# A change to a kernel

A Trainium2 kernel in Tile for eight cores. Each change is traced through the code before it is run; then its result is given, and at the end why.

## The inputs

From the reference program:

~~~python
kernel_name = 'mk_sandwich_d1_jaxref_r8_8caa69'
~~~

The reference program's inputs, by name, type and shape, before any split over the cores:

~~~text
L0_attn_x: bfloat16 [16, 256, 128]
L0_attn_fw_in_w: bfloat16 [512, 128]
L0_attn_fw_conv_w: bfloat16 [256, 1, 4]
L0_attn_fw_conv_b: bfloat16 [256]
L0_attn_fw_xproj_w: bfloat16 [40, 256]
L0_attn_fw_dt_w: bfloat16 [256, 8]
L0_attn_fw_dt_b: bfloat16 [256]
L0_attn_fw_Alog: bfloat16 [256, 16]
L0_attn_fw_Dp: bfloat16 [256]
L0_attn_fw_out_w: bfloat16 [128, 256]
L0_attn_bw_in_w: bfloat16 [512, 128]
L0_attn_bw_conv_w: bfloat16 [256, 1, 4]
L0_attn_bw_conv_b: bfloat16 [256]
L0_attn_bw_xproj_w: bfloat16 [40, 256]
L0_attn_bw_dt_w: bfloat16 [256, 8]
L0_attn_bw_dt_b: bfloat16 [256]
L0_attn_bw_Alog: bfloat16 [256, 16]
L0_attn_bw_Dp: bfloat16 [256]
L0_attn_bw_out_w: bfloat16 [128, 256]
L0_attn_proj_w: bfloat16 [128, 256]
L0_attn_proj_b: bfloat16 [128]
L0_attn_ln_w: bfloat16 [128]
L0_attn_ln_b: bfloat16 [128]
L0_ffn_w1_w: bfloat16 [512, 128]
L0_ffn_w1_s: bfloat16 [512]
L0_ffn_w2_w: bfloat16 [512, 128]
L0_ffn_w2_s: bfloat16 [512]
L0_ffn_h1_w: bfloat16 [512, 512]
L0_ffn_h1_s: bfloat16 [512]
L0_ffn_h2_w: bfloat16 [512, 512]
L0_ffn_h2_s: bfloat16 [512]
L0_ffn_w3_w: bfloat16 [128, 512]
L0_ffn_w3_s: bfloat16 [128]
~~~

## The kernel

This version passes the check below. Lines that stand in the diff are not repeated here, as marked.

~~~python
import numpy as np
import concourse.bass as bass
from concourse import mybir
AF = mybir.ActivationFunctionType
ALU = mybir.AluOpType
BF = mybir.dt.bfloat16
F32 = mybir.dt.float32
EPS = 1e-5
def input_shard_spec():
    return {"L0_attn_x": (("core_a", "core_b", "hbm"), None, None)}
def kernel(tc, ins, outs):
    from contextlib import ExitStack
    with ExitStack() as es:
        es.enter_context(tc.manual_schedule(engines={mybir.EngineType.Activation, mybir.EngineType.DVE, mybir.EngineType.Pool, mybir.EngineType.PE}))
        body(tc, ins, outs, es)
def body(tc, ins, outs, es):
    nc = tc.nc
    out = outs[0]
    V, S, G, T = nc.vector, nc.scalar, nc.gpsimd, nc.tensor
    A = lambda k: ins["L0_attn_" + k]
    W = lambda k: ins["L0_ffn_" + k]
    DIRS = ("fw", "bw")
    cp = es.enter_context(tc.sbuf_pool(name="cst", bufs=1))
    wp = es.enter_context(tc.sbuf_pool(name="wrk", bufs=2))
    pp = es.enter_context(tc.psum_pool(name="ps", bufs=2))
    dp = es.enter_context(tc.tile_pool(name="dr", bufs=1, space=bass.MemoryType.DRAM))
    def ct(shape, dt, name):
        return cp.tile(shape, dt, name=name)
    x = ct([128, 2, 2, 128], BF, "x")
    ident = ct([128, 128], BF, "ident")
    inw, convw, cvec, alog, xpw, dtw, outw = {}, {}, {}, {}, {}, {}, {}
    for d in DIRS:
        inw[d] = ct([128, 4, 128], BF, "inw" + d)
        convw[d] = ct([128, 2, 4], BF, "convw" + d)
        cvec[d] = ct([128, 3, 2], BF, "cvec" + d)
        xpw[d] = ct([40, 256], BF, "xpw" + d)
        dtw[d] = ct([128, 2, 8], BF, "dtw" + d)
        alog[d] = ct([128, 2, 16], BF, "alog" + d)
        outw[d] = ct([128, 256], BF, "outw" + d)
    def ld(eng, dst, src):
        eng.dma_start(out=dst, in_=src)
    def load(d, what, eng=None):
        eng = eng or nc.sync
        if what == "convw":
            ld(eng, convw[d][:], A(d + "_conv_w")[:, :, :].rearrange("(h p) o k -> p h (o k)", p=128))
        elif what == "inw":
            ld(eng, inw[d][:], A(d + "_in_w")[:, :].rearrange("(b p) i -> p b i", p=128))
        elif what == "alog":
            ld(eng, alog[d][:], A(d + "_Alog")[:, :].rearrange("(h p) n -> p h n", p=128))
        elif what == "xpw":
            ld(eng, xpw[d][:], A(d + "_xproj_w")[:, :])
        elif what == "dtw":
            ld(eng, dtw[d][:], A(d + "_dt_w")[:, :].rearrange("(h p) r -> p h r", p=128))
        else:
            for j, nm in enumerate(("_conv_b", "_dt_b", "_Dp")):
                ld(eng, cvec[d][:, j, :], A(d + nm)[:].rearrange("(h p) -> p h", p=128))
    spm = tc.manual_schedule(engines={mybir.EngineType.SP})
    spm.__enter__()
    load("fw", "convw", nc.scalar)
    load("fw", "inw", nc.scalar)
    ld(nc.sync, x[:, 0], A("x")[0, :, :].rearrange("(p t) d -> p t d", t=2))
    ld(nc.sync, x[:, 1], A("x")[1, :, :].rearrange("(t p) d -> p t d", t=2))
    load("fw", "alog")
    load("fw", "xpw")
    load("fw", "dtw")
    load("fw", "cvec")
    load("bw", "convw")
    load("bw", "inw")
    load("bw", "xpw")
    load("bw", "dtw")
    load("bw", "cvec")
    load("bw", "alog")
    one = ct([128, 1], F32, "one")
    junk = ct([128, 1], F32, "junk")
    wz = ct([128, 256], F32, "wz")
    mhalf = ct([128, 4], F32, "mhalf")
    ones1 = ct([1, 128], BF, "ones1")
    xT = ct([128, 2, 262], BF, "xT")
    Ebw = ct([128, 4, 128, 16], BF, "Ebw")
# ... lines 80 to 87 stand in the diff
    V.memset(xT[:, :, 0:3], 0.0)
    V.memset(xT[:, :, 259:262], 0.0)
    V.memset(ones1[:], 1.0)
    V.memset(Ebw[:, 0], 0.0)
    wzb = wz[:].bitcast(BF)
    S.activation(junk[:], one[:], AF.Exp)
    G.memset(ident[:], 0.0)
    G.affine_select(out=ident[:], in_=ident[:], compare_op=ALU.not_equal, fill=1.0, base=0,
                    pattern=[[-1, 128]], channel_multiplier=1)
    G.tensor_copy(mask[:], ident[:].unsqueeze(2).broadcast_to([128, 128, 4]))
    for a in dA:
        G.memset(a[:, :, 0:1], 0.0)
    def warm(k, n=512, tag="y"):
        for _ in range(k):
            pj = pp.tile([128, 512], F32, name="pj", tag=tag)
            T.matmul(pj[:, :n], lhsT=wzb[:, :128], rhs=wzb[:, :n], start=True, stop=True)
    def rstd_of(mv, k, nm):
        ve = wp.tile([128, k], F32, name="ve", tag="ve")
        V.tensor_scalar_add(ve[:], mv[:, :, 1], EPS)
        rs = wp.tile([128, k], F32, name="rs", tag="rs" + nm)
        G.tensor_tensor(rs[:], ve[:], mhalf[:, :k], ALU.pow)
        return rs
    def stats(srcs, nm):
        k = len(srcs)
        mv = wp.tile([128, k, 2], F32, name="mv", tag="mv" + nm)
        for i, s_ in enumerate(srcs):
            st = wp.tile([128, 6], F32, name="st", tag="st", bufs=4)
            V.bn_stats(st[:], s_)
            V.bn_aggr(mv[:, i, :], st[:])
        return mv, rstd_of(mv, k, nm)
    def tok(s, t):
        return slice(t, 256, 2) if s == 0 else slice(t * 128, (t + 1) * 128)
    cvf, negA, WK, WZ, xpT, WcT, dks = {}, {}, {}, {}, {}, {}, {}
    def prep_a(d):
        na = ct([128, 2, 16], F32, "na" + d)
        S.activation(na[:], alog[d][:], AF.Exp)
        negA[d] = ct([128, 2, 16], F32, "negA" + d)
        G.tensor_scalar(negA[d][:], na[:], -1.0, 0.0, ALU.mult, ALU.add)
    def prep_c(d):
        cvf[d] = ct([128, 3, 2], F32, "cvf" + d)
        G.tensor_copy(cvf[d][:], cvec[d][:])
    def prep_dk(d, h, eng):
        dk = wp.tile([128, 4, 128], BF, name="dk", tag="dk")
        eng.tensor_tensor(dk[:], ident[:].unsqueeze(1).broadcast_to([128, 4, 128]),
                          convw[d][:, h, :].unsqueeze(2).broadcast_to([128, 4, 128]), ALU.mult)
        dks[d, h] = dk
    def prep_w(d, h, evac, tag):
        if d not in WK:
            WK[d] = ct([128, 2, 4, 128], BF, "WK" + d)
# ... lines 137 to 159 stand in the diff
        evac(WZ[d][:], pz[:])
    u, zs, delta, Cb, duT = {}, {}, {}, {}, {}
    def conv(d, h, tag):
        pu = pp.tile([128, 2, 256], F32, name="pu", tag=tag)
        for k in range(4):
            o = k if d == "fw" else 6 - k
            T.matmul(pu[:], lhsT=WK[d][:, h, k, :], rhs=xT[:, :, o:o + 256], start=(k == 0), stop=(k == 3))
        return pu
    def usilu(d, h, pu):
        u[d, h] = ct([128, 2, 256], BF, f"u{d}{h}")
        S.activation(u[d, h][:], pu[:], AF.Silu, bias=cvf[d][:, 0, h:h + 1])
    def zproj(d, h, tag):
        pz = pp.tile([128, 2, 256], F32, name="pzp", tag=tag)
        T.matmul(pz[:], lhsT=WZ[d][:, h, :], rhs=xT[:, :, 3:259], start=True, stop=True)
        return pz
    def zsilu(d, h, pz):
        zs[d, h] = ct([128, 2, 256], BF, f"zs{d}{h}")
        S.activation(zs[d, h][:], pz[:], AF.Silu)
    def bproj(d, tag):
        pb = pp.tile([128, 4, 16], F32, name="pb", tag=tag)
        for i in range(4):
            s, t = divmod(i, 2)
            for h in range(2):
                T.matmul(pb[:, i, :], lhsT=u[d, h][:, s, t * 128:(t + 1) * 128], rhs=xpT[d][:, h, 8:24], start=(h == 0), stop=(h == 1))
        bt = ct([128, 4, 16], BF, "bt" + d)
        V.tensor_copy(bt[:], pb[:])
        return bt
    def cproj(d, evac):
        pc = pp.tile([128, 512], F32, name="pC", tag="m")
        for h in range(2):
            T.matmul(pc[:16, :], lhsT=xpT[d][:, h, 24:40], rhs=u[d, h][:], start=(h == 0), stop=(h == 1))
        cs = ct([16, 512], BF, "cs" + d)
        evac(cs[:], pc[:16, :])
        cd = dp.tile([16, 512], BF, name="cd" + d)
        nc.sync.dma_start(out=cd[:], in_=cs[:])
        Cb[d] = ct([128, 16, 512], BF, "Cb" + d)
        return cd
    def cload(d, cd, q):
        nc.sync.dma_start(out=Cb[d][:, q * 4:q * 4 + 4, :], in_=cd[q * 4:q * 4 + 4, :].unsqueeze(0).broadcast_to([128, 4, 512]))
    def ediag(bt):
        ed = Ed[:]
        nc.sync.dma_start(out=bass.AP(ed.tensor, ed.offset, [[2064, 128], [128 * 2048, 4], [1, 16]]), in_=bt[:])
    def dproj(d, h, tag):
        pd = pp.tile([128, 512], F32, name="pd", tag=tag)
        for h2 in range(2):
            T.matmul(pd[:], lhsT=WcT[d][:, h2, h * 128:(h + 1) * 128], rhs=u[d, h2][:], start=(h2 == 0), stop=(h2 == 1))
        return pd
# ... lines 207 to 216 stand in the diff
        duT[d, h] = ct([128, 4, 128], BF, f"duT{d}{h}")
        evac(duT[d, h][:], pt[:])
    DpD = {}
    def prep_dp(d):
        DpD[d] = ct([128, 2, 128], BF, "DpD" + d)
        for h in range(2):
            G.tensor_scalar(DpD[d][:, h, :], ident[:], cvf[d][:, 2, h:h + 1], 0.0, ALU.mult, ALU.add)
    def table(f):
        S.activation(junk[:], one[:], f)
    VC, SC = V.tensor_copy, S.copy
    warm(6)
    prep_dk("fw", 0, G)
    prep_dk("fw", 1, V)
    ms = [stats([x[:, s, t, :] for t in range(2)], "l1") for s in range(2)]
    prep_a("fw")
    prep_w("fw", 0, SC, "dbu")
    prep_w("fw", 1, SC, "dbu")
    table(AF.Silu)
    prep_c("fw")
    pus = [pp.tile([128, 2, 256], F32, name="pu", tag="dbu") for h in range(2)]
    def ln1(s):
        mv, rs = ms[s]
        pT = pp.tile([128, 2, 128], BF, name="pT", tag="m")
        for t in range(2):
            xn = wp.tile([128, 128], BF, name="xn", tag="xn", bufs=4)
            V.tensor_scalar(xn[:], x[:, s, t, :], mv[:, t, 0:1], rs[:, t:t + 1], ALU.subtract, ALU.mult)
            T.transpose(pT[:, t, :], xn[:], ident[:])
        for t in range(1 if s == 0 else 0):
            VC(xT[:, s, 3:259].rearrange("i (p t) -> i t p", t=2), pT[:])
        if s == 1:
            VC(xT[:, s, 3:259], pT[:].rearrange("i t p -> i (t p)"))
    def conv_s(d, s):
        for h in range(2):
            for k in range(4):
# ... lines 251 to 264 stand in the diff
    prep_dk("bw", 1, G)
    prep_c("bw")
# ... lines 267 to 277 stand in the diff
    for i in range(4):
        nc.sync.dma_start(out=Ed2[i], in_=Ebw[:, 0, :64, :].rearrange("p l n -> p (l n)"))
    cdf = cproj("fw", VC)
    cload("fw", cdf, 0)
# ... lines 282 to 297 stand in the diff
    projw = ct([128, 256], BF, "projw")
    ld(nc.sync, projw[:], A("proj_w")[:, :])
    projb = ct([1, 128], BF, "projb")
    ld(nc.sync, projb[:], A("proj_b")[:].unsqueeze(0))
    lnwb = ct([128, 2, 128], BF, "lnwb")
    ld(nc.sync, lnwb[:, 0, :], A("ln_w")[:].unsqueeze(0).broadcast_to([128, 128]))
    ld(nc.sync, lnwb[:, 1, :], A("ln_b")[:].unsqueeze(0).broadcast_to([128, 128]))
    w12 = ct([128, 2, 4, 128], BF, "w12")
    h12 = wp.tile([128, 2, 4, 512], BF, name="h12", tag="big", bufs=1)
    w3 = ct([128, 512], BF, "w3")
    sv = ct([128, 4, 4], BF, "sv")
    s3 = ct([128, 1], BF, "s3")
    for j, nm in enumerate(("w1", "w2")):
        ld(nc.sync, w12[:, j], W(nm + "_w")[:, :].rearrange("(b p) i -> p b i", p=128))
    for j, nm in enumerate(("h1", "h2")):
        ld(nc.sync, h12[:, j], W(nm + "_w")[:, :].rearrange("(b p) i -> p b i", p=128))
    ld(nc.sync, w3[:], W("w3_w")[:, :])
    for j, nm in enumerate(("w1", "w2", "h1", "h2")):
        ld(nc.sync, sv[:, j, :], W(nm + "_s")[:].rearrange("(b p) -> p b", p=128))
    ld(nc.sync, s3[:], W("w3_s")[:].unsqueeze(1))
    spm.__exit__(None, None, None)
    prT = ct([128, 2, 128], BF, "prT")
    prS = ct([128, 128], BF, "prS")
    Wo = {}
    svf = ct([128, 4, 4], F32, "svf")
    w12T = ct([128, 2, 4, 128], BF, "w12T")
    h12T = ct([128, 2, 4, 512], BF, "h12T")
    w3T = ct([128, 4, 128], BF, "w3T")
    def wt(p4, dst, nm):
        p = pp.tile([128, 4, 128], BF, name="p" + nm, tag="m")
        for b, src in enumerate(p4):
            T.transpose(p[:, b, :], src, ident[:])
        S.copy(dst, p[:, :len(p4), :])
    def prep_pr():
        wt([projw[:, i * 128:(i + 1) * 128] for i in range(2)], prT[:], "pr")
        G.tensor_add(prS[:], prT[:, 0, :], prT[:, 1, :])
    def prep_o(i):
        d = DIRS[i]
        pw = pp.tile([128, 2, 128], F32, name="pwo", tag="m")
        for h in range(2):
            T.matmul(pw[:, h, :], lhsT=outw[d][:, h * 128:(h + 1) * 128], rhs=prT[:, i, :], start=True, stop=True)
        Wo[d] = ct([128, 2, 128], BF, "Wo" + d)
        S.copy(Wo[d][:], pw[:])
    def prep_s():
        G.tensor_copy(svf[:], sv[:])
        G.tensor_scalar(svf[:, 0, :], svf[:, 0, :], 0.5, 0.0, ALU.mult, ALU.add)
        G.tensor_tensor(svf[:, 1, :], svf[:, 1, :], svf[:, 0, :], ALU.mult)
        s3f = ct([128, 1], F32, "s3f")
        G.tensor_copy(s3f[:], s3[:])
        G.tensor_scalar(w3[:], w3[:], s3f[:], 0.0, ALU.mult, ALU.add)
        for b in range(4):
            G.tensor_scalar(w12[:, 1, b, :], w12[:, 1, b, :], svf[:, 1, b:b + 1], 0.0, ALU.mult, ALU.add)
    def ffn_w(i):
        if i < 2:
            wt([w12[:, i, b, :] for b in range(4)], w12T[:, i], "w12")
        elif i < 10:
            j, kb = divmod(i - 2, 4)
            wt([h12[:, j, b, kb * 128:(kb + 1) * 128] for b in range(4)], h12T[:, j, kb, :].rearrange("p (b o) -> p b o", b=4), "h12")
        else:
# ... lines 357 to 369 stand in the diff
            if chunks[i - NB][0] == "fw":
# ... lines 371 to 376 stand in the diff
            pb = pp.tile([128, 2, 2, 256], F32, name="pbu", tag="dbu")
            n0 = c * 2
            for s in range(2):
                for t in range(2):
                    e = Efw[:, n0 // 4, s * 2 + t, :, n0 % 4:n0 % 4 + 2] if n0 < 8 else Efw2[:, s * 2 + t, :, n0 - 8:n0 - 6]
# ... lines 382 to 387 stand in the diff
                n = c * 4 + n2 * 2
                for t in range(2):
                    T.matmul(pb[:, n2 * 2:n2 * 2 + 2, t * 128:(t + 1) * 128], lhsT=duT[d, h][:, s * 2 + t, :],
# ... lines 391 to 619 stand in the diff
    dbu(0)
# ... lines 621 to 657 stand in the diff
~~~

## The check

Each version is built for the chip and then run in the instruction-level simulator with its race detector on. The run must end, and the outputs must be finite and agree with the reference within bounds. A version can fail by a data race, a semaphore race, a deadlock, NaN or inf, wrong values, a read of memory that it has not written, or a refusal by the build. The simulator fills memory that was never written with NaN and refuses most reads of bytes that still belong to an earlier tile. Tile gives a tile its slot at its first write; tiles of one tag take their slots in the order in which the code first writes them, while other ready work may be reordered; a deadlock over slots is found when the kernel is built.

## Change 1, to the kernel above

~~~diff
--- before.py
+++ after.py
@@ -80,8 +80,9 @@
     Ed = dp.tile([4, 128, 2048], BF, name="Ed")
     Ed2 = dp.tile([4, 128, 1024], BF, name="Ed2")
     mask = ct([128, 128, 4], BF, "mask")
-    NB = 7
-    dA = [ct([128, 4, 256], F32, f"dA{i}") for i in range(NB)]
+    NB = 8
+    dAt = [ct([128, 2, 4, 256], F32, f"dA{i}") for i in range(4)]
+    dA = [dAt[i // 2][:, i % 2] for i in range(NB)]
     V.memset(one[:], 1.0)
     V.memset(wz[:], 0.0)
     V.memset(mhalf[:], -0.5)
@@ -137,23 +138,23 @@
         pw = pp.tile([128, 4, 128], F32, name="pw", tag=tag)
         T.matmul(pw[:], lhsT=inw[d][:, h, :], rhs=dks[d, h][:], start=True, stop=True)
         evac(WK[d][:, h], pw[:])
-    def prep_x(d):
-        pz = pp.tile([128, 128 + 512], BF, name="pz", tag="m")
+    def prep_x(d, e1, e2, tag="m"):
+        pz = pp.tile([128, 128 + 512], BF, name="pz", tag=tag)
         for h in range(2):
             T.transpose(pz[:8, 128 + h * 128:256 + h * 128], dtw[d][:, h, :], ident[:])
         for h in range(2):
             T.transpose(pz[:, h * 40:h * 40 + 40], xpw[d][:, h * 128:(h + 1) * 128], ident[:40, :40])
         dtT = ct([8, 256], BF, "dtT" + d)
-        V.tensor_copy(dtT[:], pz[:8, 128:384])
+        e1(dtT[:], pz[:8, 128:384])
         xpT[d] = ct([128, 2, 40], BF, "xpT" + d)
-        V.tensor_copy(xpT[d][:], pz[:, 0:80].rearrange("p (h c) -> p h c", h=2))
-        pc = pp.tile([128, 2, 256], F32, name="pc", tag="m")
+        e2(xpT[d][:], pz[:, 0:80].rearrange("p (h c) -> p h c", h=2))
+        pc = pp.tile([128, 2, 256], F32, name="pc", tag=tag)
         for h in range(2):
             T.matmul(pc[:, h, :], lhsT=xpw[d][0:8, h * 128:(h + 1) * 128], rhs=dtT[:], start=True, stop=True)
         WcT[d] = ct([128, 2, 256], BF, "WcT" + d)
         return pc
-    def prep_z(d, evac):
-        pz = pp.tile([128, 2, 128], BF, name="pzz", tag="m")
+    def prep_z(d, evac, tag="m"):
+        pz = pp.tile([128, 2, 128], BF, name="pzz", tag=tag)
         for h in range(2):
             T.transpose(pz[:, h, :], inw[d][:, 2 + h, :], ident[:])
         WZ[d] = ct([128, 2, 128], BF, "WZ" + d)
@@ -207,10 +208,12 @@
     def dsoft(d, h, pd):
         delta[d, h] = ct([128, 2, 256], F32, f"delta{d}{h}")
         S.activation(delta[d, h][:].rearrange("p s l -> p (s l)"), pd[:], AF.Softplus, bias=cvf[d][:, 1, h:h + 1])
-    def dus(d, h, evac):
+    def du_mul(d, h):
         du = wp.tile([128, 2, 256], BF, name="du", tag="du", bufs=2)
         V.tensor_mul(du[:], delta[d, h][:], u[d, h][:])
-        pt = pp.tile([128, 4, 128], BF, name="pt", tag="m")
+        return du
+    def du_tr(d, h, du, evac, tag):
+        pt = pp.tile([128, 4, 128], BF, name="pt", tag=tag)
         for i in range(4):
             s, t = divmod(i, 2)
             T.transpose(pt[:, i, :], du[:, s, t * 128:(t + 1) * 128], ident[:])
@@ -251,14 +254,17 @@
                 o = k if d == "fw" else 6 - k
                 T.matmul(pus[h][:, s, :], lhsT=WK[d][:, h, k, :], rhs=xT[:, s, o:o + 256], start=(k == 0), stop=(k == 3),
                          skip_group_check=True)
-    pcw = prep_x("fw")
+    pcw = prep_x("fw", VC, VC)
     warm(2)
     ln1(0)
     SC(WcT["fw"][:], pcw[:])
     warm(1, 256)
     conv_s("fw", 0)
     ln1(1)
+    prep_z("fw", SC, "m")
+    pcw = prep_x("bw", SC, SC, "y")
     conv_s("fw", 1)
+    prep_z("bw", SC, "m")
     for h in range(2):
         usilu("fw", h, pus[h])
     prep_dk("bw", 0, G)
@@ -267,11 +273,14 @@
     prep_dp("fw")
     prep_w("bw", 0, VC, "y")
     table(AF.Softplus)
-    pd = dproj("fw", 0, "m")
-    dsoft("fw", 0, pd)
+    pd = [dproj("fw", 0, "m")]
     bt = bproj("fw", "y")
-    Efw = ct([128, 2, 4, 128, 4], BF, "Efw")
-    Efw2 = ct([128, 4, 128, 8], BF, "Efw2")
+    pd.append(dproj("fw", 1, "dbu"))
+    prep_w("bw", 1, VC, "y")
+    for h in range(2):
+        dsoft("fw", h, pd[h])
+    Efw = wp.tile([128, 4096], BF, name="Efw", tag="ea", bufs=1)[:].rearrange("p (q i l n) -> p q i l n", q=2, i=4, n=4)
+    Efw2 = wp.tile([128, 4096], BF, name="Efw2", tag="eb", bufs=1)[:].rearrange("p (i l n) -> p i l n", i=4, n=8)
     def efw(eng, q, a=0, b=4):
         eng.tensor_tensor(Efw[:, q, :, :, a:b], mask[:, :, a:b].unsqueeze(1).broadcast_to([128, 4, 128, b - a]),
                           bt[:, :, q * 4 + a:q * 4 + b].unsqueeze(2).broadcast_to([128, 4, 128, b - a]), ALU.mult)
@@ -282,16 +291,17 @@
     ed2 = Ed2[:]
     nc.sync.dma_start(out=bass.AP(ed2.tensor, ed2.offset, [[1032, 128], [128 * 1024, 4], [1, 8]]), in_=bt[:, :, 8:16])
     cload("fw", cdf, 1)
-    nc.sync.dma_start(out=Efw2[:].rearrange("p i l n -> p i (l n)"), in_=Ed2[:].rearrange("i p c -> p i c"))
+    nc.sync.dma_start(out=Efw2.rearrange("p i l n -> p i (l n)"), in_=Ed2[:].rearrange("i p c -> p i c"))
     cload("fw", cdf, 2)
     cload("fw", cdf, 3)
     for i in range(4):
         nc.sync.dma_start(out=Ed[i], in_=Ebw[:, 0].rearrange("p l n -> p (l n)"))
     table(AF.Exp)
+    efw(G, 1)
+    warm(4, tag="m")
+    du0 = du_mul("fw", 0)
     efw(V, 0)
-    efw(G, 1)
-    warm(4)
-    dus("fw", 0, VC)
+    du_tr("fw", 0, du0, VC, "m")
     prep_dp("bw")
     for d in DIRS:
         ld(nc.sync, outw[d][:], A(d + "_out_w")[:, :])
@@ -357,13 +367,14 @@
             wt([w3[:, b * 128:(b + 1) * 128] for b in range(4)], w3T[:], "w3")
     yps, yg, pbs, hhs, gs = {}, {}, {}, {}, {}
     chunks = [("fw", 0, h, c) for h in range(2) for c in range(8)] + \
-             [("bw", s, h, c) for s in range(2) for h in range(2) for c in range(4)]
+             [("bw", 0, h, c) for h in range(2) for c in range(4)] + \
+             [("hf", t, h, c) for t in (1, 0) for h in range(2) for c in range(2)]
     LAST = len(chunks) - 1
     def exps(i):
         d, s, h, c = chunks[i]
         a = dA[i % NB]
         if d == "fw":
-            av = a[:].rearrange("p (s n) l -> p s n l", s=2)
+            av = a.rearrange("p (s n) l -> p s n l", s=2)
             for n in range(2):
                 S.activation(av[:, :, n, 1:256], delta[d, h][:, :, 1:256], AF.Exp, scale=negA[d][:, h, c * 2 + n:c * 2 + n + 1])
         else:
@@ -371,6 +382,26 @@
                 G.memset(a[:, :, 255:256], 0.0)
             for n in range(4):
                 S.activation(a[:, n, 0:255], delta[d, h][:, s, 0:255], AF.Exp, scale=negA[d][:, h, c * 4 + n:c * 4 + n + 1])
+    def pair_view(k):
+        return dAt[k][:].rearrange("p u n l -> p u (n l)").rearrange("p u (n l) -> p u n l", l=128)
+    def exps_pair(k):
+        h, c = divmod(k, 2)
+        av = pair_view(k)
+        for n in range(8):
+            S.activation(av[:, :, n, :], delta["bw", h][:, 1, :].rearrange("p (u l) -> p u l", u=2), AF.Exp,
+                         scale=negA["bw"][:, h, c * 8 + n:c * 8 + n + 1])
+        G.memset(av[:, 1, :, 127:128], 0.0)
+    carry = {}
+    def carry_in(k):
+        av = pair_view(k)
+        cy = wp.tile([128, 8], BF, name="cy", tag="cy", bufs=2)
+        G.tensor_tensor(cy[:], av[:, 0, :, 127], hhs[24 + k][:].rearrange("p (n l) -> p n l", l=128)[:, :, 0], ALU.mult)
+        G.memset(av[:, 0, :, 127:128], 0.0)
+        carry[k] = cy
+    def da_of(i):
+        if i < 24:
+            return dA[i % NB].rearrange("p n l -> p (n l)")
+        return dAt[(i - 24) % 4][:, 1 if i < 28 else 0].rearrange("p n l -> p (n l)")
     def dbu(i, fill=True):
         d, s, h, c = chunks[i]
         if d == "fw":
@@ -382,6 +413,16 @@
                     T.matmul(pb[:, s, :, t * 128:(t + 1) * 128], lhsT=duT[d, h][:, s * 2 + t, :],
                              rhs=e.rearrange("p l n -> p n l"), start=(t == 0), stop=(t == 1), skip_group_check=True)
             pbs[i] = pb[:].rearrange("p s n l -> p (s n l)")
+        elif d == "hf":
+            pb = pp.tile([128, 8, 128], F32, name="pbu", tag="dbu")
+            for n2 in range(2):
+                n = c * 8 + n2 * 4
+                T.matmul(pb[:, n2 * 4:n2 * 4 + 4, :], lhsT=duT["bw", h][:, 2 + s, :],
+                         rhs=Ebw[:, 2 + s, :, n:n + 4].rearrange("p l n -> p n l"), start=True, stop=(s == 1), skip_group_check=True)
+                if s == 0:
+                    T.matmul(pb[:, n2 * 4:n2 * 4 + 4, 127], lhsT=ident[:], rhs=carry[i - 28][:, n2 * 4:n2 * 4 + 4],
+                             start=False, stop=True, skip_group_check=True)
+            pbs[i] = pb[:].rearrange("p n l -> p (n l)")
         else:
             pb = pp.tile([128, 4, 256], F32, name="pbu", tag="dbu")
             for n2 in range(2):
@@ -391,229 +432,246 @@
                              rhs=Ebw[:, s * 2 + t, :, n:n + 2].rearrange("p l n -> p n l"), start=(t == 0), stop=(t == 1),
                              skip_group_check=True)
             pbs[i] = pb[:].rearrange("p n l -> p (n l)")
-    def scan(i):
-        d, s, h, c = chunks[i]
-        hh = wp.tile([128, 1024], BF, name="hh", tag="hh", bufs=4)
-        hhs[i] = hh
-        av = dA[i % NB][:].rearrange("p n l -> p (n l)")
-        bv = pbs[i]
+    def scan(i, a=0, b=1024):
+        d = chunks[i][0]
+        if a == 0 or i not in hhs:
+            hhs[i] = wp.tile([128, 1024], BF, name="hh", tag="hh", bufs=4)
+        hh = hhs[i][:, a:b]
+        av, bv = da_of(i)[:, a:b], pbs[i][:, a:b]
         if d == "fw":
-            V.tensor_tensor_scan(hh[:], av, bv, 0.0, ALU.mult, ALU.add)
+            V.tensor_tensor_scan(hh, av, bv, 0.0, ALU.mult, ALU.add)
         else:
             V.tensor_tensor_scan(hh[:, ::-1], av[:, ::-1], bv[:, ::-1], 0.0, ALU.mult, ALU.add)
-    def cmul(i, eng=None):
+    def cmul(i, eng=None, n0=0, n1=8):
         eng = eng or G
         d, s, h, c = chunks[i]
+        if i not in gs:
+            gs[i] = wp.tile([128, 1024], BF, name="g", tag="g", bufs=4)
+        g = gs[i][:]
         if d == "fw":
-            g = wp.tile([128, 2, 2, 256], BF, name="g", tag="g", bufs=4)
-            eng.tensor_tensor(g[:], hhs[i][:].rearrange("p (s n l) -> p s n l", s=2, n=2),
+            eng.tensor_tensor(g.rearrange("p (s n l) -> p s n l", s=2, n=2), hhs[i][:].rearrange("p (s n l) -> p s n l", s=2, n=2),
                               Cb[d][:, c * 2:c * 2 + 2, :].rearrange("p n (s l) -> p s n l", s=2), ALU.mult)
+        elif d == "bw":
+            eng.tensor_tensor(g.rearrange("p (n l) -> p n l", n=4), hhs[i][:].rearrange("p (n l) -> p n l", n=4),
+                              Cb[d][:, c * 4:c * 4 + 4, 0:256], ALU.mult)
         else:
-            g = wp.tile([128, 4, 256], BF, name="g", tag="g", bufs=4)
-            eng.tensor_tensor(g[:], hhs[i][:].rearrange("p (n l) -> p n l", n=4), Cb[d][:, c * 4:c * 4 + 4, s * 256:(s + 1) * 256], ALU.mult)
-        gs[i] = g
-    def yacc(i):
+            eng.tensor_tensor(g.rearrange("p (n l) -> p n l", n=8)[:, n0:n1, :], hhs[i][:].rearrange("p (n l) -> p n l", n=8)[:, n0:n1, :],
+                              Cb["bw"][:, c * 8 + n0:c * 8 + n1, 256 + s * 128:384 + s * 128], ALU.mult)
+    def yacc(i, n0=0, n1=8):
         d, s, h, c = chunks[i]
         key = (d, s, h)
-        if c == 0:
-            yps[key] = pp.tile([128, 512], F32, name="yp", tag="y")
-            yp = yps[key]
+        if c == 0 and n0 == 0:
+            yp = yps[key] = pp.tile([128, 512], F32, name="yp", tag="y")
             if d == "fw":
                 T.matmul(yp[:], lhsT=DpD[d][:, h, :], rhs=u[d, h][:], start=True, stop=False)
+            elif d == "bw":
+                T.matmul(yp[:, :256], lhsT=DpD[d][:, h, :], rhs=u[d, h][:, s, :], start=True, stop=False)
             else:
-                T.matmul(yp[:, :256], lhsT=DpD[d][:, h, :], rhs=u[d, h][:, s, :], start=True, stop=False)
+                T.matmul(yp[:, :128], lhsT=DpD["bw"][:, h, :], rhs=u["bw", h][:, 1, s * 128:(s + 1) * 128], start=True, stop=False)
         yp = yps[key]
+        g = gs[i][:]
         if d == "fw":
+            gv = g.rearrange("p (s n l) -> p s n l", s=2, n=2)
             for n in range(2):
-                T.matmul(yp[:], lhsT=ident[:], rhs=gs[i][:, :, n, :], start=False, stop=(c == 7 and n == 1))
+                T.matmul(yp[:], lhsT=ident[:], rhs=gv[:, :, n, :], start=False, stop=(c == 7 and n == 1))
+        elif d == "bw":
+            for n in range(4):
+                T.matmul(yp[:, :256], lhsT=ident[:], rhs=g[:, n * 256:(n + 1) * 256], start=False, stop=(c == 3 and n == 3))
         else:
-            for n in range(4):
-                T.matmul(yp[:, :256], lhsT=ident[:], rhs=gs[i][:, n, :], start=False, stop=(c == 3 and n == 3))
+            for n in range(n0, n1):
+                T.matmul(yp[:, :128], lhsT=ident[:], rhs=g[:, n * 128:(n + 1) * 128], start=False, stop=(c == 1 and n == 7))
     def ygate(i):
         d, s, h, c = chunks[i]
-        yp = yps[d, s, h]
         if d == "fw" and c == 7:
             yg[d, h] = ct([128, 2, 256], BF, f"yg{d}{h}")
-            V.tensor_mul(yg[d, h][:], yp[:].rearrange("p (s l) -> p s l", s=2), zs[d, h][:])
+            V.tensor_mul(yg[d, h][:], yps[d, s, h][:].rearrange("p (s l) -> p s l", s=2), zs[d, h][:])
         elif d == "bw" and c == 3:
             yg[d, s, h] = ct([128, 256], BF, f"yg{d}{s}{h}")
-            V.tensor_mul(yg[d, s, h][:], yp[:, :256], zs[d, h][:, s, :])
+            V.tensor_mul(yg[d, s, h][:], yps[d, s, h][:, :256], zs[d, h][:, s, :])
+        elif d == "hf" and c == 1:
+            if s == 1:
+                yg["bw", 1, h] = ct([128, 256], BF, f"ygb1{h}")
+            V.tensor_mul(yg["bw", 1, h][:, s * 128:(s + 1) * 128], yps[d, s, h][:, :128], zs["bw", h][:, 1, s * 128:(s + 1) * 128])
     class Post:
-        def __init__(self, s, tag):
-            self.s, self.tag = s, tag
+        def __init__(self, s, ts, nm, tag):
+            self.s, self.ts, self.nm, self.tag = s, ts, nm, tag
+            self.k = len(ts)
+            self.N = 128 * self.k
         def ps(self, shape, dt, name, tag=None):
             return pp.tile(shape, dt, name=name, tag=tag or self.tag)
-        def po_a(self, tag="m"):
+        def sb(self, shape, dt, name):
+            return wp.tile(shape, dt, name=name, tag=name + self.nm, bufs=1)
+        def stats(self, f, nm):
+            self.mv, self.rs = stats([f(i) for i in range(self.k)], nm + self.nm)
+        def po_a(self, tag=None):
             s = self.s
-            self.po = po = self.ps([128, 2, 128], F32, "po", tag)
-            for t in range(2):
-                T.matmul(po[:, t, :], lhsT=ones1[:], rhs=projb[:], start=(t == 0), stop=False, skip_group_check=True)
-                T.matmul(po[:, t, :], lhsT=xT[:, s, 3:259][:, tok(s, t)], rhs=prS[:], start=False, stop=False, skip_group_check=True)
+            self.po = po = self.ps([128, self.k, 128], F32, "po", tag)
+            for i, t in enumerate(self.ts):
+                T.matmul(po[:, i, :], lhsT=ones1[:], rhs=projb[:], start=(i == 0), stop=False, skip_group_check=True)
+                T.matmul(po[:, i, :], lhsT=xT[:, s, 3:259][:, tok(s, t)], rhs=prS[:], start=False, stop=False, skip_group_check=True)
                 for h in range(2):
-                    T.matmul(po[:, t, :], lhsT=yg["fw", h][:, s, tok(s, t)], rhs=Wo["fw"][:, h, :], start=False, stop=False, skip_group_check=True)
-                T.matmul(po[:, t, :], lhsT=yg["bw", s, 0][:, tok(s, t)], rhs=Wo["bw"][:, 0, :], start=False, stop=False, skip_group_check=True)
+                    T.matmul(po[:, i, :], lhsT=yg["fw", h][:, s, tok(s, t)], rhs=Wo["fw"][:, h, :], start=False, stop=False, skip_group_check=True)
+                T.matmul(po[:, i, :], lhsT=yg["bw", s, 0][:, tok(s, t)], rhs=Wo["bw"][:, 0, :], start=False, stop=False, skip_group_check=True)
         def po_b(self):
             s, po = self.s, self.po
-            for t in range(2):
-                T.matmul(po[:, t, :], lhsT=yg["bw", s, 1][:, tok(s, t)], rhs=Wo["bw"][:, 1, :], start=False, stop=(t == 1), skip_group_check=True)
+            for i, t in enumerate(self.ts):
+                T.matmul(po[:, i, :], lhsT=yg["bw", s, 1][:, tok(s, t)], rhs=Wo["bw"][:, 1, :], start=False, stop=(i == self.k - 1), skip_group_check=True)
         def ln_a(self):
             po = self.po
-            self.mv, self.rs = stats([po[:, t, :] for t in range(2)], "p1")
-            self.t0 = wp.tile([128, 2, 128], F32, name="t0", tag="t0", bufs=1)
-            for t in range(2):
-                V.scalar_tensor_tensor(self.t0[:, t, :], po[:, t, :], self.mv[:, t, 0:1], lnwb[:, 0, :], ALU.subtract, ALU.mult)
+            self.stats(lambda i: po[:, i, :], "p1")
+            self.t0 = self.sb([128, self.k, 128], F32, "t0")
+            for i in range(self.k):
+                V.scalar_tensor_tensor(self.t0[:, i, :], po[:, i, :], self.mv[:, i, 0:1], lnwb[:, 0, :], ALU.subtract, ALU.mult)
         def ln_b(self):
-            t1 = wp.tile([128, 2, 128], F32, name="t1", tag="t1", bufs=1)
-            for t in range(2):
-                V.scalar_tensor_tensor(t1[:, t, :], self.t0[:, t, :], self.rs[:, t:t + 1], lnwb[:, 1, :], ALU.mult, ALU.add)
-            self.mv, self.rs = stats([t1[:, t, :] for t in range(2)], "p2")
-            for t in range(2):
-                V.tensor_scalar(t1[:, t, :], t1[:, t, :], self.mv[:, t, 0:1], 0.0, ALU.subtract, ALU.add)
-            self.t1 = t1
+            t1 = self.t1 = self.sb([128, self.k, 128], F32, "t1")
+            for i in range(self.k):
+                V.scalar_tensor_tensor(t1[:, i, :], self.t0[:, i, :], self.rs[:, i:i + 1], lnwb[:, 1, :], ALU.mult, ALU.add)
+            self.stats(lambda i: t1[:, i, :], "p2")
+            for i in range(self.k):
+                V.tensor_scalar(t1[:, i, :], t1[:, i, :], self.mv[:, i, 0:1], 0.0, ALU.subtract, ALU.add)
         def ln_c(self):
-            x2 = wp.tile([128, 2, 128], F32, name="x2", tag="x2")
-            for t in range(2):
-                V.scalar_tensor_tensor(x2[:, t, :], self.t1[:, t, :], self.rs[:, t:t + 1], x[:, self.s, t, :], ALU.mult, ALU.add)
-            self.x2 = x2
-            self.mv, self.rs = stats([x2[:, t, :] for t in range(2)], "p3")
-        def ln_d(self):
-            pT = self.ps([128, 256], BF, "pT2")
-            for t in range(2):
+            x2 = self.x2 = self.sb([128, self.k, 128], F32, "x2")
+            for i, t in enumerate(self.ts):
+                V.scalar_tensor_tensor(x2[:, i, :], self.t1[:, i, :], self.rs[:, i:i + 1], x[:, self.s, t, :], ALU.mult, ALU.add)
+            self.stats(lambda i: x2[:, i, :], "p3")
+        def ln_d(self, evac):
+            pT = self.ps([128, self.N], BF, "pT2")
+            for i in range(self.k):
                 xn = wp.tile([128, 128], BF, name="xn2", tag="xn", bufs=4)
-                V.tensor_scalar(xn[:], self.x2[:, t, :], self.mv[:, t, 0:1], self.rs[:, t:t + 1], ALU.subtract, ALU.mult)
-                T.transpose(pT[:, t * 128:(t + 1) * 128], xn[:], ident[:])
-            self.xT2 = wp.tile([128, 256], BF, name="xn2T", tag="xn2T")
-            VC(self.xT2[:], pT[:])
-            self.hT = wp.tile([128, 4, 256], BF, name="hT", tag="hT", bufs=1)
+                V.tensor_scalar(xn[:], self.x2[:, i, :], self.mv[:, i, 0:1], self.rs[:, i:i + 1], ALU.subtract, ALU.mult)
+                T.transpose(pT[:, i * 128:(i + 1) * 128], xn[:], ident[:])
+            self.xT2 = self.sb([128, self.N], BF, "xn2T")
+            evac(self.xT2[:], pT[:])
+            if self.s == 0:
+                hb = wp.tile([128, 4096], BF, name="hba", tag="ea", bufs=1)[:, :3072]
+            else:
+                if "hb" not in yg:
+                    yg["hb"] = wp.tile([128, 4096], BF, name="hbb", tag="eb", bufs=1)
+                hb = yg["hb"][:, self.ts[0] * 2048:self.ts[0] * 2048 + 1536]
+            self.hT, self.g0, self.g1 = [hb[:, a * 4 * self.N:(a + 1) * 4 * self.N].rearrange("p (j n) -> p j n", j=4) for a in range(3)]
+            self.gl = {}
         def glu_mm(self, j):
-            pa = self.ps([128, 2, 256], F32, "pa")
+            pa = self.ps([128, 2, self.N], F32, "pa")
             for i in range(2):
                 T.matmul(pa[:, i, :], lhsT=w12T[:, i, j, :], rhs=self.xT2[:], start=True, stop=True)
-            th = wp.tile([128, 256], F32, name="th", tag="th")
+            th = wp.tile([128, self.N], F32, name="th", tag="th" + self.nm, bufs=2)
             S.activation(th[:], pa[:, 0, :], AF.Tanh, scale=svf[:, 0, j:j + 1])
-            return pa, th
-        def glu_v(self, j, pa, th):
-            sa = wp.tile([128, 256], F32, name="sa", tag="sa")
+            self.gl[j] = pa, th
+        def glu_v(self, j):
+            pa, th = self.gl[j]
+            sa = wp.tile([128, self.N], F32, name="sa", tag="sa" + self.nm, bufs=2)
             V.scalar_tensor_tensor(sa[:], th[:], 1.0, pa[:, 0, :], ALU.add, ALU.mult)
             V.tensor_mul(self.hT[:, j, :], pa[:, 1, :], sa[:])
         def hid(self, l, js):
-            cur = self.hT if l == 0 else self.g0
-            if js[0] == 0:
-                nx = wp.tile([128, 4, 256], BF, name="gT", tag=f"gT{l}", bufs=1)
-                if l == 0:
-                    self.g0 = nx
-                else:
-                    self.g1 = nx
-            nx = self.g0 if l == 0 else self.g1
+            cur, nx = (self.hT, self.g0) if l == 0 else (self.g0, self.g1)
             for j in js:
-                pg = self.ps([128, 256], F32, "pg")
+                pg = self.ps([128, self.N], F32, "pg")
                 for k in range(4):
                     T.matmul(pg[:], lhsT=h12T[:, l, k, j * 128:(j + 1) * 128], rhs=cur[:, k, :], start=(k == 0), stop=(k == 3))
                 S.activation(nx[:, j, :], pg[:], AF.Gelu, scale=svf[:, 2 + l, j:j + 1])
         def fin_a(self):
-            self.po = po = self.ps([128, 2, 128], F32, "po3")
-            for t in range(2):
+            self.po = po = self.ps([128, self.k, 128], F32, "po3")
+            for i in range(self.k):
                 for k in range(4):
-                    T.matmul(po[:, t, :], lhsT=self.g1[:, k, t * 128:(t + 1) * 128], rhs=w3T[:, k, :], start=(k == 0), stop=(k == 3))
-            self.mv, self.rs = stats([po[:, t, :] for t in range(2)], "p4")
-            self.y = wp.tile([128, 2, 128], F32, name="y", tag="t0", bufs=1)
-            for t in range(2):
-                V.tensor_scalar(self.y[:, t, :], po[:, t, :], self.mv[:, t, 0:1], 0.0, ALU.subtract, ALU.add)
+                    T.matmul(po[:, i, :], lhsT=self.g1[:, k, i * 128:(i + 1) * 128], rhs=w3T[:, k, :], start=(k == 0), stop=(k == 3))
+            self.stats(lambda i: po[:, i, :], "p4")
+            self.y = self.sb([128, self.k, 128], F32, "t0")
+            for i in range(self.k):
+                V.tensor_scalar(self.y[:, i, :], po[:, i, :], self.mv[:, i, 0:1], 0.0, ALU.subtract, ALU.add)
         def fin_b(self):
-            self.ob = wp.tile([128, 256], BF, name="ob", tag="ob")
-            for t in range(2):
-                V.scalar_tensor_tensor(self.ob[:, t * 128:(t + 1) * 128], self.y[:, t, :], self.rs[:, t:t + 1], self.x2[:, t, :], ALU.mult, ALU.add)
+            self.ob = self.sb([128, self.N], BF, "ob")
+            for i in range(self.k):
+                V.scalar_tensor_tensor(self.ob[:, i * 128:(i + 1) * 128], self.y[:, i, :], self.rs[:, i:i + 1], self.x2[:, i, :], ALU.mult, ALU.add)
         def gather(self):
             s = self.s
             if "ev" not in yg:
-                yg["ev"] = wp.tile([128, 2, 8, 256], BF, name="ev", tag="big", bufs=1)
-            ev = yg["ev"][:, s]
+                yg["ev"] = wp.tile([128, 4 * 8 * 128], BF, name="ev", tag="big", bufs=1)
+            o = 0 if s == 0 else 2048 + self.ts[0] * 1024
+            ev = yg["ev"][:, o:o + 8 * self.N].rearrange("p (r f) -> p r f", r=8)
             with tc.collective(replica_groups=[list(range(8))], shared_outs=[ev], sems=1) as cc:
                 (recv,) = cc.sems
                 inc = cc.remote_dma_broadcast_einops(ev, self.ob[:], remote_sem=recv, repeat="R p f -> S p R f")
                 cc.wait_inc(recv, inc, acquire=[ev])
-            ov = out[:, :, :].rearrange("(r s) (p t) d -> s p r (t d)", s=2, t=2)
             if s == 0:
-                nc.sync.dma_start(out=ov[s], in_=ev)
+                nc.sync.dma_start(out=out[:, :, :].rearrange("(r s) (p t) d -> s p r (t d)", s=2, t=2)[0], in_=ev)
             else:
-                for t in range(2):
-                    ot = out[:, :, :].rearrange("(r s) (t p) d -> s t p r d", s=2, t=2)
-                    nc.sync.dma_start(out=ot[s, t], in_=ev[:, :, t * 128:(t + 1) * 128])
-    P0, P1 = Post(0, "m"), Post(1, "dbu")
+                nc.sync.dma_start(out=out[:, :, :].rearrange("(r s) (t p) d -> s t p r d", s=2, t=2)[1, self.ts[0]], in_=ev)
+    P0, PU, PL = Post(0, (0, 1), "a", "m"), Post(1, (1,), "b", "m"), Post(1, (0,), "c", "dbu")
     ex = {}
-    def slot_pre(i):
+    def slot(i):
         if i == 0:
-            prep_w("bw", 1, VC, "y")
-            prep_z("fw", SC)
-            prep_z("bw", SC)
+            ex["du"] = du_mul("fw", 1)
+            du_tr("fw", 1, ex["du"], SC, "y")
+            SC(WcT["bw"][:], pcw[:])
             prep_a("bw")
         elif i == 1:
-            pcw = prep_x("bw")
-            SC(WcT["bw"][:], pcw[:])
-            ex["z0"] = zproj("fw", 0, "y")
+            ex["u0"] = conv("bw", 0, "m")
         elif i == 2:
-            ex["u0"] = conv("bw", 0, "m")
-        elif i == 3:
             ex["u1"] = conv("bw", 1, "m")
         elif i == 4:
+            ex["z0"] = zproj("fw", 0, "y")
             table(AF.Silu)
             usilu("bw", 0, ex["u0"])
             usilu("bw", 1, ex["u1"])
-            ex["z1"] = zproj("fw", 1, "m")
             zsilu("fw", 0, ex["z0"])
-            zsilu("fw", 1, ex["z1"])
+        elif i == 6:
+            zsilu("fw", 1, zproj("fw", 1, "m"))
+            zsilu("bw", 0, zproj("bw", 0, "m"))
+            zsilu("bw", 1, zproj("bw", 1, "y"))
+            table(AF.Softplus)
+        elif i == 7:
             for h in range(2):
-                zsilu("bw", h, zproj("bw", h, "m"))
-            table(AF.Softplus)
-        elif i == 5:
-            dsoft("fw", 1, dproj("fw", 1, "m"))
-            dsoft("bw", 0, dproj("bw", 0, "m"))
-        elif i == 6:
-            dsoft("bw", 1, dproj("bw", 1, "m"))
+                dsoft("bw", h, dproj("bw", h, "m"))
             table(AF.Exp)
-            dus("fw", 1, VC)
-        elif i == 9:
+        elif i == 8:
             btb = bproj("bw", "m")
             ediag(btb)
             nc.sync.dma_start(out=Ebw[:].rearrange("p i l n -> p i (l n)"), in_=Ed[:].rearrange("i p c -> p i c"))
+        elif i == 9:
             cdb = cproj("bw", SC)
             for q in range(4):
                 cload("bw", cdb, q)
-        elif i == 10:
-            dus("bw", 0, SC)
-        elif i == 11:
-            dus("bw", 1, SC)
-            prep_s()
+        elif i in (10, 11):
+            du_tr("bw", i - 10, du_mul("bw", i - 10), SC, "m")
+            if i == 11:
+                prep_s()
         elif i == 12:
             prep_pr()
         elif i in (13, 14):
             prep_o(i - 13)
-        elif 15 <= i <= 25:
+        elif 15 <= i <= 24:
             ffn_w(i - 15)
-    def slot_post(i):
-        if i == 24:
+        if i == 25:
+            ffn_w(10)
             P0.po_a()
-        elif i == 26:
             P0.po_b()
             P0.ln_a()
+        elif i == 26:
+            P0.ln_b()
         elif i == 27:
-            P0.ln_b()
+            P0.ln_c()
+            table(AF.Gelu)
         elif i == 28:
-            P0.ln_c()
+            P0.ln_d(SC)
+            P0.glu_mm(0)
+            P0.glu_mm(1)
         elif i == 29:
-            P0.ln_d()
-            table(AF.Gelu)
-            ex["g0"] = P0.glu_mm(0)
-            ex["g1"] = P0.glu_mm(1)
+            P0.glu_v(0)
+            P0.glu_v(1)
+            P0.glu_mm(2)
+            P0.glu_mm(3)
         elif i == 30:
-            P0.glu_v(0, *ex["g0"])
-            P0.glu_v(1, *ex["g1"])
-            for j in (2, 3):
-                P0.glu_v(j, *P0.glu_mm(j))
+            P0.glu_v(2)
+            P0.glu_v(3)
+            PU.po_a()
+            PU.po_b()
+            PU.ln_a()
+            P0.hid(0, [0, 1])
         elif i == 31:
-            P0.hid(0, [0, 1, 2, 3])
-    ne = 0
-    upto = {0: 5, 1: 6, 2: 7, 3: 8, 4: 8, 5: 8, 6: 10, 7: 11}
+            PU.ln_b()
+            P0.hid(0, [2, 3])
+    ne = ny = 0
+    upto = {0: 5, 1: 7, 2: 9, 3: 10, 4: 10, 5: 10, 6: 10, 7: 12}
     for _ in range(3):
         exps(ne)
         ne += 1
@@ -621,37 +679,56 @@
     for i in range(LAST + 1):
         if i < LAST:
             dbu(i + 1)
-        slot_pre(i)
-        scan(i)
-        while ne < min(upto.get(i, i + 4), LAST + 1):
+        if i < LAST:
+            scan(i)
+        else:
+            scan(i, 512, 1024)
+            scan(i, 0, 512)
+        while ne < min(upto.get(i, i + 5), 24):
             exps(ne)
             ne += 1
+        if i in (17, 19, 21, 23):
+            exps_pair((i - 17) // 2)
+        if 25 <= i <= 28:
+            carry_in(i - 25)
         if i < LAST:
             cmul(i)
-        if i >= 3:
-            yacc(i - 3)
-            ygate(i - 3)
-        slot_post(i)
-    cmul(LAST, V)
-    P1.po_a("y")
-    yacc(LAST - 2)
+        lag = 3 if i < 23 else 2
+        while ny <= i - lag:
+            yacc(ny)
+            ygate(ny)
+            ny += 1
+        slot(i)
+    cmul(LAST, G, 4, 8)
+    cmul(LAST, V, 0, 4)
+    PL.po_a("y")
     yacc(LAST - 1)
-    yacc(LAST)
+    yacc(LAST, 0, 8)
+    PU.ln_c()
     ygate(LAST)
-    P1.po_b()
-    P1.ln_a()
-    P0.hid(1, [0, 1])
-    P1.ln_b()
-    P0.hid(1, [2, 3])
-    P1.ln_c()
+    PL.po_b()
+    PL.ln_a()
+    PU.ln_d(SC)
+    PL.ln_b()
+    for j in range(4):
+        PU.glu_mm(j)
+        PU.glu_v(j)
+    PL.ln_c()
+    P0.hid(1, [0, 1, 2, 3])
+    PL.ln_d(VC)
+    for j in range(4):
+        PL.glu_mm(j)
+        PL.glu_v(j)
+    PU.hid(0, [0, 1, 2, 3])
     P0.fin_a()
-    P1.ln_d()
+    PL.hid(0, [0, 1, 2, 3])
     P0.fin_b()
-    for j in range(4):
-        P1.glu_v(j, *P1.glu_mm(j))
     P0.gather()
-    P1.hid(0, [0, 1, 2, 3])
-    P1.hid(1, [0, 1, 2, 3])
-    P1.fin_a()
-    P1.fin_b()
-    P1.gather()
+    PU.hid(1, [0, 1, 2, 3])
+    PL.hid(1, [0, 1, 2, 3])
+    PU.fin_a()
+    PU.fin_b()
+    PU.gather()
+    PL.fin_a()
+    PL.fin_b()
+    PL.gather()
~~~

### Trace

1. Hunks in order.
 - Lines 80: `NB` goes from 7 to 8. `dA` becomes views into four `dAt` tiles [128,2,4,256] F32.
 - 137: `prep_x` and `prep_z` take evacuators and a PSUM tag.
 - 207: `dus` is split into `du_mul` and `du_tr`.
 - 251–291: the prologue is reordered. `Efw`/`Efw2` move to `wrk` tags "ea"/"eb", bufs=1.
 - 357–391: sample 1 of the backward pass becomes "hf" half chunks, with `exps_pair`, `carry_in`, `da_of` and a carry matmul.
 - 391–619: `scan`, `cmul` and `yacc` take ranges. `Post` is parameterised into P0, PU and PL. `slot` replaces `slot_pre`/`slot_post`.
 - 621 on: the main loop splits the last scan in two, and the tail is reordered.

2. Do the `dA` views keep their zero columns? `G.memset(a[:, :, 0:1], 0.0)` runs on all eight views. Forward `exps` writes 1:256, so column 0 stays zero. For chunks 16..23, `chunks[i - NB]` is 8..15, all "fw", so column 255 is zeroed for each. Backward `exps` writes 0:255. Every element has a writer, and the question closes.

3. Does `exps_pair(k)` overwrite live data? At i=17, k=0 and it writes `dAt[0]`, which is dA[0] and dA[1], read by chunks 16 and 17. Both scans are already issued, and Tile orders the write after them. At i=23, k=3 covers dA[6] and dA[7], chunks 22 and 23. The `exps` calls stop at 24, the last being `exps(23)` at i=19. The view is [128,2,8,128]; `delta` viewed as [128,2,128] matches `av[:, :, n, :]`. Position 127 of u=1 is l=255 and is zeroed. This closes.

4. Is the carry right and in time? `carry_in(k)` runs at i=25+k and reads `hhs[24 + k]`, written by the previous trip's scan. Four "hh" buffers leave room for it to stay live. It forms a[127]·h[128] and then zeroes a[127]. `dbu(28)` is issued at i=27 after `carry[0]` at i=25, and `dbu(31)` at i=30 after `carry[3]` at i=28. Tag "cy" has two slots: `carry[2]` is written at i=27 after `dbu(28)` has been issued, so its release is ahead of it. The operands are SBUF only, so GpSimd is allowed.

5. Does the carry matmul accumulate? The first matmul has `start=True` over `pb[:, n2*4:n2*4+4, :]`, 512 fp32, one 2 KiB bank. The second has `start=False` on column 127 of the same four segments. By the Trainium skill's PSUM page, a matmul without the first flag adds where the written bit is set, and the first matmul set those columns. n2=1 uses the second bank. It adds correctly.

6. Do the PSUM tags still fit? "m" and "y" need one bank per slot, "dbu" two; with bufs=2 that is 2·(1+1+2)=8 banks. Is there a slot cycle? `pcw` for "bw" holds one "y" slot from `prep_x("bw", SC, SC, "y")` until slot(0). `prep_w`, `bproj` and `du_tr` rotate through the other, each evacuated before the next, given allocation from free slots. `u0` and `u1` hold both "m" slots over i=2..4 and nothing takes "m" at i=3. `glu_mm(0)` and `glu_mm(1)` hold "m" until `glu_v` at i=29, before `glu_mm(2)`. In the tail `PL.po_a("y")` plus the `yp` of (hf,0,1) make two "y" tiles. No cycle shows.

7. Are moved reads written first? `P0.po_a` at i=25 needs chunk 23, gated at i=25 by lag 2, before `slot(i)`. `PU.po_a` at i=30 needs chunk 27, gated at i=29. `PL.po_a` needs `yg["bw",1,0][:, 0:128]`, gated for chunk 29 at i=31. "ea" is reused by `hba` at i=29, long after the last `Efw` read in `dbu(11)`. Those orders hold. Space: `Efw` and `Efw2` only change pool, `dAt` adds 4 KiB, three 2 KiB tiles go and small per-`Post` tiles come; the growth is small.

8. Now the split last scan. The loop runs, at i=31, `scan(i, 512, 1024)` then `scan(i, 0, 512)`. The recurrence splits cleanly, since 512 is a segment edge and a is zero at each segment's position 127. Do both calls write the same tile? The code is:
 `if a == 0 or i not in hhs:`
 `    hhs[i] = wp.tile([128, 1024], BF, name="hh", tag="hh", bufs=4)`
 First call: a=512 and 31 is not in `hhs`, so a tile X is made; the scan writes X[:, 512:1024]. Second call: a=0, so the condition is true although 31 is in `hhs`. A second tile Y replaces X under `hhs[31]`; the scan writes Y[:, 0:512] only.

9. Who reads the missing half? After the loop, `cmul(LAST, G, 4, 8)` takes `hhs[i][:].rearrange("p (n l) -> p n l", n=8)[:, 4:8, :]`, which is columns 512..1023 of `hhs[31]`, now Y. No line writes Y[:, 512:1024]; X, which holds the values, is read by nobody. Tag "hh" has four slots. Tiles 0..30, X and Y make 33 first writes, so Y takes a slot that an earlier scan result filled, such as that of chunk 28 once `cmul(28)` has released it. Columns 512..1023 there are bytes of the earlier tile, which the simulator refuses to read.

10. Does anything close this? `cmul(LAST, V, 0, 4)` reads Y[:, 0:512], which is written. `carry_in` reads only `hhs[24..27]`. For all other chunks `scan(i)` has a=0 and b=1024, one tile fully written, so only chunk 31 is hit. No other line writes `hhs`. Slot release does not block: chunk 28's product, issued at i=28, frees a slot that Y can take, so the build finds no cycle here.

11. The rest of the tail, briefly. `yacc(LAST, 0, 8)` reads `gs[31]`, whose two halves come from G and V under one tile kept by `if i not in gs`; that guard lacks the a==0 clause. `hb` ranges for PU (2048..3583) and PL (0..1535) are disjoint in "eb". `ev` offsets 0, 3072 and 2048 do not overlap, with sizes 2048, 1024 and 1024.

12. Weighing: the PSUM rotation, the carry and the pair views hold as printed. The fault of steps 8–9 is met on every schedule: GpSimd's product for n=4..7 of the last chunk reads half a tile that was never written under that name and holds older bytes. The forecast is a refused read at that instruction, ahead of any wrong value reaching the output.

Verdict before the run: it reads memory that it has not written, or goes out of bounds (chance of passing: 3 in 100).

### Result

The version read memory that it had not written, or went out of bounds.

~~~text
concourse.bass_interp.WorkerFailure: Worker process crashed during simulation: 1 (exit code 1), 2 (exit code 1), 3 (exit code 1), 4 (exit code 1), 5 (exit code 1), 6 (exit code 1), 7 (exit code 1), 8 (exit code 1)
Worker 1 raised RuntimeError: Attempt to read data for sbuf tensor hh_1275 (id: 223) accessed memory that's potentially conflicting with
- hh_1147 (line 438, id: 197)
(The other workers' errors are in this exception's `raised`, and on stderr.)
~~~

## Trying a fix

Step 8 of the trace found this fault and step 9 its reader. `hh_1275` is the tile the message says is being read, fitting the second tile under `hhs[31]`; `hh_1147` is the conflicting earlier tile, and line 438 and id 197 belong to it. Both half scans must share one tile.

~~~diff
--- before.py
+++ after.py
@@ -435,5 +435,5 @@
     def scan(i, a=0, b=1024):
         d = chunks[i][0]
-        if a == 0 or i not in hhs:
+        if i not in hhs:
             hhs[i] = wp.tile([128, 1024], BF, name="hh", tag="hh", bufs=4)
         hh = hhs[i][:, a:b]
~~~

The call with `a` = 512 makes the tile and the call with `a` = 0 finds it, so both halves of `hhs[31]` are written before the two `cmul` calls. Every other chunk is scanned once and still gets its own tile. Tag "hh" sees 32 tiles instead of 33, so slots and space gain no load. The remaining risk is a second fault in the tail, in the carry values or in the three gathers; their printed indices and ranges agree. Chance of passing: 85 in 100.

The patched version passed the check.

The run confirms that one tile for both half scans cures the fault, and that the carry, the tail and the three gathers pass the check behind it; the patched version was not run on a chip. Nothing of the change is given up: the last scan stays split and no order is added. The guard `if i not in gs:` in `cmul` already has this form, so no other printed place needs mending.

## Why change 1 failed

For most reads, a tile's bytes must be written under its own name before they are read. The rule comes from the check's text, by which the simulator refuses most reads of bytes that still belong to an earlier tile. Before the change, each `scan(i)` made one tile and wrote all of it in one call.

A chip would be harmed (not run): by the code, stale scan values would be multiplied and summed into the last `yp`.

The trace in hindsight. The trace's forecast was right, and steps 8 and 9 decided it.

One false step: step 7 says that `P0.po_a` needs chunk 23 and `PU.po_a` needs chunk 27. `po_a` reads the backward `yg` of h=0 only, which chunks 19 and 25 complete; chunks 23 and 27 are needed by `po_b`, called right after it in the same slot, so the closure holds.

The i=29 that step 7 gives for the reuse of "ea" stands. `P0.ln_d(SC)` calls for the tile at i=28, but its first write is in `P0.glu_v(0)` at i=29, and a tile gets its slot at its first write.

Step 7's space sum is not totalled, and step 6 leans partly on slot allocation it does not show. The patched version's pass settles that the build finds room and no slot cycle, and that the carry and pair views agree with the reference in the simulator. The trace named no second fault, and the run showed none.

To carry over. When a change splits one full write of a pool tile into ranged calls, check that the guard creating the tile fires once for all the calls in the order they are made, and that the ranges together cover every later read.
